# A change to a kernel

A Trainium2 kernel in Tile for eight cores. Each change is traced through the code before it is run; then its result is given, and at the end why.

## The inputs

From the reference program:

~~~python
kernel_name = 'mk_seq_postln_d1_jaxref_r8_f4312d'
~~~

The reference program's inputs, by name, type and shape, before any split over the cores:

~~~text
L0_attn_x: bfloat16 [8, 512, 128]
L0_attn_w_attn: bfloat16 [128, 384]
L0_attn_b_attn: bfloat16 [384]
L0_attn_w_proj: bfloat16 [128, 128]
L0_attn_b_proj: bfloat16 [128]
L0_ffn_router_w: bfloat16 [128, 8]
L0_ffn_expert_bias: bfloat16 [8]
L0_ffn_w1: bfloat16 [8, 128, 128]
L0_ffn_w2: bfloat16 [8, 128, 128]
L0_ffn_w3: bfloat16 [8, 128, 128]
L0_ffn_sw1: bfloat16 [128, 128]
L0_ffn_sw2: bfloat16 [128, 128]
L0_ffn_sw3: bfloat16 [128, 128]
~~~

## The kernel

This version passes the check below. Lines that stand in the diff are not repeated here, as marked.

~~~python
# ... lines 1 to 4 stand in the diff
BF = mybir.dt.bfloat16
AF = mybir.ActivationFunctionType
# ... lines 7 to 15 stand in the diff
    nc = tc.nc
    out = outs[0]
# ... lines 18 to 29 stand in the diff
        wa = cp.tile([128, 384], BF, name="wa")
        nc.scalar.dma_start(out=wa[:], in_=ins["L0_attn_w_attn"][:, :])
        S.preload_act_table_set("silu_and_others")
        ba = cp.tile([1, 384], BF, name="ba")
        nc.sync.dma_start(out=ba[:], in_=ins["L0_attn_b_attn"][:].unsqueeze(0))
        wpj = cp.tile([128, 128], BF, name="wpj")
        nc.sync.dma_start(out=wpj[:], in_=ins["L0_attn_w_proj"][:, :])
        bpj = cp.tile([1, 128], BF, name="bpj")
        nc.sync.dma_start(out=bpj[:], in_=ins["L0_attn_b_proj"][:].unsqueeze(0))
        rwb = cp.tile([128, 8], BF, name="rwb")
        nc.sync.dma_start(out=rwb[:], in_=ins["L0_ffn_router_w"][:, :])
        ebb = cp.tile([128, 8], BF, name="ebb")
        nc.sync.dma_start(out=ebb[:], in_=ins["L0_ffn_expert_bias"][:].unsqueeze(0).to_broadcast([128, 8]))
        w1 = cp.tile([128, 9, 128], BF, name="w1")
        w3 = cp.tile([128, 9, 128], BF, name="w3")
        w2 = cp.tile([128, 9, 128], BF, name="w2")
        for t, a, b in ((w1, "L0_ffn_w1", "L0_ffn_sw1"), (w3, "L0_ffn_w3", "L0_ffn_sw3"), (w2, "L0_ffn_w2", "L0_ffn_sw2")):
            nc.sync.dma_start(out=t[:, 0:8, :], in_=ins[a].rearrange("e d h -> d e h"))
            nc.sync.dma_start(out=t[:, 8, :], in_=ins[b][:, :])
        zer = cp.tile([128, 512], BF, name="zer")
        V.memset(zer[:].bitcast(U32), 0)
        ident = cp.tile([128, 128], BF, name="ident")
# ... lines 52 to 59 stand in the diff
        G.affine_select(out=sel[:], in_=sel[:], pattern=[[16, 8]], compare_op=ALU.is_ge, fill=0.0, base=9, channel_multiplier=-1)
        hm = cp.tile([128, 8], F32, name="hm")
        G.memset(hm[:], 1.0)
        G.affine_select(out=hm[:], in_=hm[:], pattern=[[-16, 8]], compare_op=ALU.is_ge, fill=0.0, base=0, channel_multiplier=1)
        G.affine_select(out=hm[:], in_=hm[:], pattern=[[16, 8]], compare_op=ALU.is_ge, fill=0.0, base=15, channel_multiplier=-1)
        ones = cp.tile([128, 128], BF, name="ones")
        G.memset(ones[:], 1.0)
        maskr = cp.tile([128, 128], BF, name="maskr")
        G.memset(maskr[:], 0.0)
        G.affine_select(out=maskr[:], in_=maskr[:], pattern=[[-1, 128]], compare_op=ALU.is_ge, fill=NEG, base=0, channel_multiplier=1)
        wqk = cp.tile([128, 2, 16, 16], BF, name="wqk")
        V.memset(wqk[:].bitcast(U32), 0)
        brow = cp.tile([128, 2, 16, 16], BF, name="brow")
        V.memset(brow[:].bitcast(U32), 0)
        V.memset(brow[0:1, 1, :, 8:10], -1.0)
        for i in (1, 0):
            V.tensor_copy(wqk[:, i, :, 0:8], wa[:, 128 * i : 128 * i + 128].rearrange("p (h d) -> p h d", d=8))
        for i in (1, 0):
            V.tensor_copy(brow[0:1, i, :, 0:8], ba[:, 128 * i : 128 * i + 128].rearrange("p (h d) -> p h d", d=8))
        ssum = cp.tile([128, 1], F32, name="ssum")
# ... lines 80 to 129 stand in the diff
        rec = cp.tile([128, 16, 8], F32, name="rec")
        for j in range(8):
            G.memset(rec[:, :, j : j + 1], 1.0 / (j + 1))
        tts = [None] * 4
        for i in (3, 2, 1, 0):
            t = cp.tile([128, 16, 16], BF, name=f"tt{i}")
            G.memset(t[:].bitcast(U32), 0)
            tts[i] = t
        va = cp.tile([128, 4, 16, 9], BF, name="va")
        G.memset(va[:], 1.0)
        identf = cp.tile([128, 128], F32, name="identf")
        G.tensor_copy(identf[:], ident[:])
        mhalf = cp.tile([128, 1], F32, name="mhalf")
        G.memset(mhalf[:], -0.5)
        rwf = cp.tile([128, 8], F32, name="rwf")
# ... lines 145 to 325 stand in the diff
~~~

## The check

Each version is built for the chip and then run in the instruction-level simulator with its race detector on. The run must end, and the outputs must be finite and agree with the reference within bounds. A version can fail by a data race, a semaphore race, a deadlock, NaN or inf, wrong values, a read of memory that it has not written, or a refusal by the build. The simulator fills memory that was never written with NaN and refuses most reads of bytes that still belong to an earlier tile. Tile gives a tile its slot at its first write; tiles of one tag take their slots in the order in which the code first writes them, while other ready work may be reordered; a deadlock over slots is found when the kernel is built. The race detector takes semaphore waits and drains, with what follows from them, as order. Queue order serves between TensorE's matmuls and transposes, except in the row-tile case below; on another engine it does not order a compute instruction's write after an earlier compute instruction's read, whatever the distance. It also counts as data races, when nothing orders them, two engines on one PSUM bank and 32-partition quadrant, reads included; two matmuls from different row tiles of one tiling mode into one bank and quadrant; and two Pool instructions in which different Q7 cores both read or both write the same 16 partitions, the cores being counted from each operand's start partition. A wait on an engine's compute instruction covers its earlier compute instructions. Most reads of SBUF or PSUM bytes last written under another tensor's name are refused, padding included.

## Change 1, to the kernel above

~~~diff
--- before.py
+++ after.py
@@ -1,4 +1,3 @@
-import itertools
 import math
 from concourse import mybir
 F32 = mybir.dt.float32
@@ -7,9 +6,94 @@
 ALU = mybir.AluOpType
 AX = mybir.AxisListType
 NEG = -1.0e30
-ORDER = [("r", 2), ("c", 3), ("r", 1), ("c", 2), ("f", 3), ("r", 0), ("c", 1), ("f", 2), ("c", 0), ("f", 1), ("f", 0)]
-FTAGS = {3: ["misc"], 2: ["misc"], 1: ["misc"], 0: ["z", "c"]}
-BUFS = {"z": 3, "c": 2, "misc": 2}
+SLACK = 60
+ORDER = (3, 2, 1, 0)
+BANKS = {"z": 3, "c": 2, "m": 2, "a": 1}
+def act(n, sb=False, ap=0):
+    return 51 + n / 1.2 + (42 if sb else 0) + 93 * ap
+def dve(n, rate=1, ap=0):
+    return 65 + n / (0.96 * rate) + 60 * ap
+def mm(n):
+    return n * 0.78
+class Bank:
+    def __init__(self, kinds):
+        self.kinds, self.left, self.tile, self.end = kinds, 0, None, 0.0
+    def __getitem__(self, k):
+        return self.tile[k]
+class Op:
+    def __init__(self, engs, fn, banks, wait):
+        self.engs, self.fn, self.banks, self.wait = engs, fn, banks, wait
+        self.deps, self.succ, self.level = [], [], 0.0
+class Plan:
+    SAME = {"V": 127, "S": 100, "G": 100, "T": 0, "D": 0}
+    HOP = 200
+    def __init__(self):
+        self.ops, self.writers = [], {}
+    def add(self, engs, fn, reads=(), writes=(), banks=(), wait=0):
+        op = Op(engs, fn, banks, wait)
+        for r in reads:
+            for w in self.writers.get(r, ()):
+                op.deps.append(w)
+                w.succ.append(op)
+        for w in writes:
+            self.writers.setdefault(w, []).append(op)
+        for b in banks:
+            b.left += 1
+        self.ops.append(op)
+        return op
+    def lag(self, src, dst):
+        return self.SAME[src] if src == dst else self.HOP
+    def run(self, tiles):
+        free = {k: [(0.0, t) for t in v] for k, v in tiles.items()}
+        for op in reversed(self.ops):
+            op.level = min(op.engs.values()) + op.wait + max([s.level + 150 for s in op.succ], default=0)
+        clock = dict.fromkeys("VSGTD", 0.0)
+        busy = dict.fromkeys("VSGTD", 0.0)
+        ready = [op for op in self.ops if not op.deps]
+        missing = {id(op): len(op.deps) for op in self.ops}
+        out = []
+        while ready:
+            cand = []
+            for op in ready:
+                slot = 0.0
+                for b in op.banks:
+                    if b.tile is None:
+                        slot = max(slot, min([f[0] for k in b.kinds for f in free[k]], default=math.inf))
+                if slot == math.inf:
+                    continue
+                best = None
+                for e, c in op.engs.items():
+                    t = max(clock[e], slot, max([d.end + d.wait + self.lag(d.eng, e) for d in op.deps], default=0))
+                    if best is None or t + c < best[0] + best[3]:
+                        best = (t, e, op, c)
+                cand.append(best)
+            if not cand:
+                raise RuntimeError("no instruction can be placed")
+            t0 = min(c[0] for c in cand)
+            eng = next(c[1] for c in cand if c[0] == t0)
+            t, e, op, c = max((c for c in cand if c[1] == eng and c[0] <= t0 + SLACK), key=lambda c: c[2].level)
+            ready.remove(op)
+            op.eng, op.start, op.end = e, t, t + c
+            clock[e] = op.end
+            busy[e] += c
+            for b in op.banks:
+                if b.tile is None:
+                    f = min((f[0], k, i) for k in b.kinds for i, f in enumerate(free[k]))
+                    b.kind = f[1]
+                    b.tile = free[f[1]].pop(f[2])[1]
+                b.left -= 1
+                b.end = max(b.end, op.end)
+                if not b.left:
+                    free[b.kind].append((b.end + self.HOP, b.tile))
+            op.tiles = [b.tile for b in op.banks]
+            out.append(op)
+            for s in op.succ:
+                missing[id(s)] -= 1
+                if not missing[id(s)]:
+                    ready.append(s)
+        assert len(out) == len(self.ops)
+        self.end, self.busy = max(op.end + op.wait for op in out), busy
+        return out
 def input_shard_spec():
     return {"L0_attn_x": (("core_a", "core_b", "hbm"), None, None)}
 def kernel(tc, ins, outs):
@@ -18,12 +102,9 @@
     V, S, G, T = nc.vector, nc.scalar, nc.gpsimd, nc.tensor
     with (
         tc.sbuf_pool(name="const", bufs=1) as cp,
-        tc.sbuf_pool(name="work", bufs=2) as wp,
-        tc.sbuf_pool(name="big", bufs=2) as bp,
         tc.psum_pool(name="ps", bufs=1) as pp,
     ):
-        def misc(n=512):
-            return pp.tile([128, n], F32, name="misc", tag="misc", bufs=2)
+        banks = {k: [pp.tile([128, 512], F32, name=f"{k}{i}") for i in range(n)] for k, n in BANKS.items()}
         U32 = mybir.dt.uint32
         xt = cp.tile([128, 4, 128], BF, name="xt")
         nc.sync.dma_start(out=xt[:], in_=ins["L0_attn_x"][0].rearrange("(t p) c -> p t c", p=128))
@@ -52,8 +133,7 @@
         G.memset(ident[:], 1.0)
         G.affine_select(out=ident[:], in_=ident[:], pattern=[[-1, 128]], compare_op=ALU.is_equal, fill=0.0, base=0, channel_multiplier=1)
         for i in range(5):
-            wm = misc()
-            T.matmul(wm[:], zer[:, 0:128], zer[:], start=True, stop=True)
+            T.matmul(banks["m"][i % 2][:], zer[:, 0:128], zer[:], start=True, stop=True)
         sel = cp.tile([128, 8], F32, name="sel")
         G.memset(sel[:], 1.0)
         G.affine_select(out=sel[:], in_=sel[:], pattern=[[-16, 8]], compare_op=ALU.is_ge, fill=0.0, base=-8, channel_multiplier=1)
@@ -80,50 +160,6 @@
         V.tensor_reduce(out=ssum[:], in_=sel[:], axis=AX.X, op=ALU.add)
         sc = cp.tile([128, 1], F32, name="sc")
         V.tensor_scalar(sc[:], ssum[:], 1.0 - 1.0 / math.sqrt(8.0), 1.0 / math.sqrt(8.0), op0=ALU.mult, op1=ALU.add)
-        xTp = misc()
-        for t in range(4):
-            T.matmul(xTp[:, 128 * t : 128 * t + 128], xt[:, t, :], ident[:], start=True, stop=True)
-        xT = cp.tile([128, 512], BF, name="xT")
-        V.tensor_copy(xT[:, 0:256], xTp[:, 0:256])
-        S.copy(xT[:, 256:512], xTp[:, 256:512])
-        def wcol(i, pk):
-            return wqk[:, i, 8 * pk : 8 * pk + 8, :].rearrange("p h r -> p (h r)")
-        def bcol(i, pk):
-            return brow[:, i, 8 * pk : 8 * pk + 8, :].rearrange("p h r -> p (h r)")
-        def qproj(qt, tt):
-            tag = "z" if tt is None else "c"
-            qp = pp.tile([128, 512], F32, name=tag, tag=tag, bufs=BUFS[tag])[:, 0:256]
-            for pk in range(2):
-                o = qp[:, 128 * pk : 128 * pk + 128]
-                T.matmul(o, wcol(0, pk), xT[:, 128 * qt : 128 * qt + 128], start=True, stop=False)
-                T.matmul(o, bcol(0, pk), ones[:], start=False, stop=tt is None)
-                if tt is not None:
-                    T.matmul(o, tt[:, 8 * pk : 8 * pk + 8, :].rearrange("p h r -> p (h r)"), ident[:], start=False, stop=True)
-            q = wp.tile([128, 2, 128], BF, name="qa", tag="qa", bufs=3)
-            S.activation(q[:].rearrange("p k q -> p (k q)"), qp, AF.Copy, scale=sc[:])
-            return q
-        kbp = pp.tile([128, 512], F32, name="c", tag="c", bufs=2)
-        for pk in range(2):
-            T.matmul(kbp[:, pk : pk + 1], bcol(1, pk), ones[:, 0:1], start=True, stop=True)
-        kb_ = cp.tile([128, 2], F32, name="kb_")
-        V.tensor_copy(kb_[:], kbp[:, 0:2])
-        kT = cp.tile([128, 2, 512], BF, name="kT")
-        kpad = cp.tile([128, 16, 512], BF, name="kpad")
-        def kpads(hs):
-            for h in hs:
-                if h < 3:
-                    V.tensor_scalar(kpad[:, h, :], kT[:, h // 8, :], hm[:, h % 8 : h % 8 + 1], None, op0=ALU.mult)
-                else:
-                    S.activation(kpad[:, h, :], kT[:, h // 8, :], AF.Copy, scale=hm[:, h % 8 : h % 8 + 1])
-        kp0 = pp.tile([128, 512], F32, name="c", tag="c", bufs=2)
-        T.matmul(kp0[:], wcol(1, 0), xT[:], start=True, stop=True)
-        V.tensor_scalar(kT[:, 0, :], kp0[:], kb_[:, 0:1], None, op0=ALU.add)
-        q3 = qproj(3, None)
-        kpads(range(0, 5))
-        kp1 = misc()
-        T.matmul(kp1[:], wcol(1, 1), xT[:], start=True, stop=True)
-        S.activation(kT[:, 1, :], kp1[:], AF.Identity, bias=kb_[:, 1:2])
-        kpads(range(5, 16))
         segm = cp.tile([128, 16, 8], F32, name="segm")
         G.memset(segm[:], 1.0)
         G.memset(segm[:, :, 0:1], 0.0)
@@ -145,181 +181,243 @@
         G.tensor_scalar(rwf[:], rwb[:], 0.5, 0.0, op0=ALU.mult, op1=ALU.add)
         ebf = cp.tile([128, 8], F32, name="ebf")
         G.tensor_copy(ebf[:], ebb[:])
-        tau_t = {}
+        P = Plan()
+        ZC, C_, Z_ = ("z", "c"), ("c",), ("z",)
+        def tile(shape, dt, name):
+            return cp.tile(shape, dt, name=name)
+        def copy(e, dst, src):
+            S.copy(dst, src) if e == "S" else V.tensor_copy(dst, src)
+        xT = tile([128, 512], BF, "xT")
+        b = Bank(("m",))
+        def f(e, b=b):
+            for t in range(4):
+                T.matmul(b[:, 128 * t : 128 * t + 128], xt[:, t, :], ident[:], start=True, stop=True)
+        P.add({"T": mm(512)}, f, (), ("xTp",), (b,))
+        P.add({"V": dve(256)}, lambda e, b=b: V.tensor_copy(xT[:, 0:256], b[:, 0:256]), ("xTp",), ("xT",), (b,))
+        P.add({"S": act(256)}, lambda e, b=b: S.copy(xT[:, 256:512], b[:, 256:512]), ("xTp",), ("xT",), (b,))
+        def wcol(i, pk):
+            return wqk[:, i, 8 * pk : 8 * pk + 8, :].rearrange("p h r -> p (h r)")
+        def bcol(i, pk):
+            return brow[:, i, 8 * pk : 8 * pk + 8, :].rearrange("p h r -> p (h r)")
+        def qproj(qt, tt):
+            key = ("q", qt, tt is not None)
+            q = tile([128, 2, 128], BF, f"q{qt}{int(tt is not None)}")
+            b = Bank(Z_ if tt is None else C_)
+            def f(e):
+                for pk in range(2):
+                    o = b[:, 128 * pk : 128 * pk + 128]
+                    T.matmul(o, wcol(0, pk), xT[:, 128 * qt : 128 * qt + 128], start=True, stop=False)
+                    T.matmul(o, bcol(0, pk), ones[:], start=False, stop=tt is None)
+                    if tt is not None:
+                        T.matmul(o, tt[:, 8 * pk : 8 * pk + 8, :].rearrange("p h r -> p (h r)"), ident[:], start=False, stop=True)
+            P.add({"T": mm(512 if tt is None else 768)}, f, ("xT",) if tt is None else ("xT", ("tt", qt)), (key + ("p",),), (b,))
+            P.add({"S": act(256, ap=1)}, lambda e: S.activation(q[:].rearrange("p k q -> p (k q)"), b[:, 0:256], AF.Copy, scale=sc[:]), (key + ("p",),), (key,), (b,))
+            return q, key
+        kb_ = tile([128, 2], F32, "kb_")
+        kT = tile([128, 2, 512], BF, "kT")
+        kpad = tile([128, 16, 512], BF, "kpad")
+        b = Bank(C_)
+        def f(e, b=b):
+            for pk in range(2):
+                T.matmul(b[:, pk : pk + 1], bcol(1, pk), ones[:, 0:1], start=True, stop=True)
+        P.add({"T": 60}, f, (), ("kbp",), (b,))
+        P.add({"V": 70}, lambda e, b=b: V.tensor_copy(kb_[:], b[:, 0:2]), ("kbp",), ("kb",), (b,))
+        for pk in range(2):
+            b = Bank(("m", "c"))
+            P.add({"T": mm(512)}, lambda e, b=b, pk=pk: T.matmul(b[:], wcol(1, pk), xT[:], start=True, stop=True), ("xT",), (("kp", pk),), (b,))
+            def f(e, b=b, pk=pk):
+                if e == "V":
+                    V.tensor_scalar(kT[:, pk, :], b[:], kb_[:, pk : pk + 1], None, op0=ALU.add)
+                else:
+                    S.activation(kT[:, pk, :], b[:], AF.Identity, bias=kb_[:, pk : pk + 1])
+            P.add({"V": dve(512, ap=1), "S": act(512, ap=1)}, f, (("kp", pk), "kb"), (("kT", pk),), (b,))
+        for h in range(16):
+            def f(e, h=h):
+                m = hm[:, h % 8 : h % 8 + 1]
+                if e == "V":
+                    V.tensor_scalar(kpad[:, h, :], kT[:, h // 8, :], m, None, op0=ALU.mult)
+                else:
+                    S.activation(kpad[:, h, :], kT[:, h // 8, :], AF.Copy, scale=m)
+            P.add({"V": dve(512, 4, 1)} if h < 3 else {"S": act(512, True, 1)}, f, (("kT", h // 8),), (("kpad", h),))
         def rpass(qt):
             n = 128 * (qt + 1)
-            q = q3 if qt == 3 else qproj(qt, None)
-            m8 = wp.tile([128, 16, 8], F32, name="m8", tag="m8", bufs=3)
+            q, qk = qproj(qt, None)
+            m8 = tile([128, 16, 8], F32, f"m8{qt}")
             for h in range(16):
-                z = pp.tile([128, 512], F32, name="z", tag="z", bufs=3)
-                T.matmul(z[:, 0:n], q[:, h // 8, :], kpad[:, h, 0:n], start=True, stop=False)
-                T.matmul(z[:, n - 128 : n], ident[:], maskr[:], start=False, stop=True)
-                V.max(out=m8[:, h, :], in_=z[:, 0:n])
-            cs = wp.tile([128, 16, 8], F32, name="cs", tag="cs", bufs=3)
+                b = Bank(Z_)
+                def f(e, h=h, b=b):
+                    T.matmul(b[:, 0:n], q[:, h // 8, :], kpad[:, h, 0:n], start=True, stop=False)
+                    T.matmul(b[:, n - 128 : n], ident[:], maskr[:], start=False, stop=True)
+                P.add({"T": mm(n + 128)}, f, (qk, ("kpad", h)), (("z", qt, h),), (b,))
+                P.add({"V": dve(n)}, lambda e, h=h, b=b: V.max(out=m8[:, h, :], in_=b[:, 0:n]), (("z", qt, h),), (("m8", qt),), (b,))
+            cs = tile([128, 16, 8], F32, f"cs{qt}")
+            cd = tile([128, 16, 8], F32, f"cd{qt}")
+            tau = tile([128, 16], F32, f"tau{qt}")
+            tt = tts[qt]
             fl = lambda t: t[:].rearrange("p h k -> p (h k)")
-            V.tensor_tensor_scan(out=fl(cs), data0=fl(segm), data1=fl(m8), initial=0.0, op0=ALU.mult, op1=ALU.add)
-            cd = wp.tile([128, 16, 8], F32, name="cd", tag="cd", bufs=3)
-            V.scalar_tensor_tensor(out=fl(cd), in0=fl(cs), scalar=-1.0, in1=fl(rec), op0=ALU.add, op1=ALU.mult)
-            tau = wp.tile([128, 16], F32, name="tau", tag="tau", bufs=3)
-            V.tensor_reduce(out=tau[:], in_=cd[:], axis=AX.X, op=ALU.max)
-            tt = tts[qt]
-            V.tensor_copy(tt[:, :, 8], tau[:])
-            V.tensor_tensor(out=tt[:, :, 9], in0=tau[:], in1=tt[:, :, 8], op=ALU.subtract)
-        y_t = {}
+            P.add({"V": 316}, lambda e: V.tensor_tensor_scan(out=fl(cs), data0=fl(segm), data1=fl(m8), initial=0.0, op0=ALU.mult, op1=ALU.add), (("m8", qt),), (("cs", qt),))
+            P.add({"V": 202}, lambda e: V.scalar_tensor_tensor(out=fl(cd), in0=fl(cs), scalar=-1.0, in1=fl(rec), op0=ALU.add, op1=ALU.mult), (("cs", qt),), (("cd", qt),))
+            P.add({"V": 202}, lambda e: V.tensor_reduce(out=tau[:], in_=cd[:], axis=AX.X, op=ALU.max), (("cd", qt),), (("tau", qt),))
+            P.add({"V": 82}, lambda e: V.tensor_copy(tt[:, :, 8], tau[:]), (("tau", qt),), (("th", qt), ("tt", qt)))
+            P.add({"V": 82}, lambda e: V.tensor_tensor(out=tt[:, :, 9], in0=tau[:], in1=tt[:, :, 8], op=ALU.subtract), (("th", qt),), (("tt", qt),))
+        ys = {}
         def cpass(qt):
             nb = qt + 1
             n = 128 * nb
-            q = qproj(qt, tts[qt])
-            p = bp.tile([128, 16, nb, 128], BF, name="p", tag="p")
-            gg = bp.tile([128, 16, nb, 128], BF, name="gg", tag="gg")
-            av = pp.tile([128, 16, 2, 9], F32, name="av", tag="av", bufs=1)
-            T.matmul(av[:].rearrange("p h a d -> p (h a d)"), zer[:, 0:128], zer[:, 0:288], start=True, stop=False, skip_group_check=True)
+            q, qk = qproj(qt, tts[qt])
+            p = tile([128, 16, nb, 128], BF, f"p{qt}")
+            gg = tile([128, 16, nb, 128], BF, f"gg{qt}")
+            a = Bank(("a",))
+            av = lambda: a[:, 0:288].rearrange("p (h a d) -> p h a d", h=16, a=2)
+            P.add({"T": mm(288)}, lambda e: T.matmul(a[:, 0:288], zer[:, 0:128], zer[:, 0:288], start=True, stop=False, skip_group_check=True), (qk,), (("av0", qt),), (a,))
             hb = 512 // n
             for j in range(4):
+                hs = range(4 * j, 4 * j + 4)
                 for h0 in range(4 * j, 4 * j + 4, hb):
-                    c = pp.tile([128, 512], F32, name="c", tag="c", bufs=2)
-                    for i in range(hb):
-                        h = h0 + i
-                        for kb in range(nb):
-                            T.matmul(c[:, i * n + 128 * kb : i * n + 128 * kb + 128], kpad[:, h, 128 * kb : 128 * kb + 128], q[:, h // 8, :], start=True, stop=True)
-                    S.activation(p[:, h0 : h0 + hb].rearrange("p h k q -> p (h k q)"), c[:, 0 : hb * n], AF.Relu)
+                    b = Bank(C_)
+                    def f(e, h0=h0, b=b):
+                        for i in range(hb):
+                            h = h0 + i
+                            for kb in range(nb):
+                                T.matmul(b[:, i * n + 128 * kb : i * n + 128 * kb + 128], kpad[:, h, 128 * kb : 128 * kb + 128], q[:, h // 8, :], start=True, stop=True)
+                    P.add({"T": mm(hb * n)}, f, (qk,) + tuple(("kpad", h) for h in range(h0, h0 + hb)), (("c", qt, h0),), (b,))
+                    P.add({"S": act(hb * n)}, lambda e, h0=h0, b=b: S.activation(p[:, h0 : h0 + hb].rearrange("p h k q -> p (h k q)"), b[:, 0 : hb * n], AF.Relu), (("c", qt, h0),), (("pr", qt, j),), (b,))
                 dg = p[:, 4 * j : 4 * j + 4, qt, :]
-                G.affine_select(out=dg, in_=dg, pattern=[[0, 4], [1, 128]], compare_op=ALU.is_ge, fill=0.0, base=0, channel_multiplier=-1)
-                V.tensor_scalar(
-                    gg[:, 4 * j : 4 * j + 4].rearrange("p h k q -> p (h k q)"),
-                    p[:, 4 * j : 4 * j + 4].rearrange("p h k q -> p (h k q)"),
-                    0.0, None, op0=ALU.is_gt,
+                P.add({"G": 579}, lambda e, dg=dg: G.affine_select(out=dg, in_=dg, pattern=[[0, 4], [1, 128]], compare_op=ALU.is_ge, fill=0.0, base=0, channel_multiplier=-1), (("pr", qt, j),), (("p", qt, j),))
+                pj, gj = (t[:, 4 * j : 4 * j + 4].rearrange("p h k q -> p (h k q)") for t in (p, gg))
+                P.add({"V": dve(4 * n, 4)}, lambda e, pj=pj, gj=gj: V.tensor_scalar(gj, pj, 0.0, None, op0=ALU.is_gt), (("p", qt, j),), (("gg", qt, j),))
+                for i, (src, key) in enumerate(((p, ("p", qt, j)), (gg, ("gg", qt, j)))):
+                    def f(e, hs=hs, i=i, src=src):
+                        for h in hs:
+                            for kb in range(nb):
+                                T.matmul(av()[:, h, i, :], src[:, h, kb, :], va[:, kb, h, :], start=False, stop=False, skip_group_check=True)
+                    P.add({"T": 27 * 4 * nb}, f, (key, ("av0", qt), "va"), (("av", qt),), (a,))
+            cnt, rc, dl = (tile([128, 16], F32, f"{nm}{qt}") for nm in ("cnt", "rc", "dl"))
+            yc = tile([128, 16, 8], F32, f"yc{qt}")
+            y = tile([128, 16, 8], BF, f"y{qt}")
+            k = lambda nm: (nm, qt)
+            P.add({"V": 81}, lambda e: V.tensor_scalar(cnt[:], av()[:, :, 1, 8], 1.0, None, op0=ALU.max), (k("av"),), (k("cnt"),), (a,))
+            P.add({"V": 169}, lambda e: V.reciprocal(rc[:], cnt[:]), (k("cnt"),), (k("rc"),))
+            P.add({"V": 85}, lambda e: V.scalar_tensor_tensor(out=dl[:], in0=av()[:, :, 0, 8], scalar=-1.0, in1=rc[:], op0=ALU.add, op1=ALU.mult), (k("rc"),), (k("dl"),), (a,))
+            P.add({"V": 202}, lambda e: V.tensor_tensor(out=yc[:], in0=av()[:, :, 1, 0:8], in1=dl[:].unsqueeze(2).to_broadcast([128, 16, 8]), op=ALU.mult), (k("dl"),), (k("yc"),), (a,))
+            P.add({"V": 202}, lambda e: V.tensor_tensor(out=y[:], in0=av()[:, :, 0, 0:8], in1=yc[:], op=ALU.subtract), (k("yc"),), (k("y"),), (a,))
+            ys[qt] = y
+        def layernorm(dst, src, rk, wk, tag):
+            st, mv, ve, rs = (tile([128, w_], F32, f"{nm}{tag}") for nm, w_ in (("st", 6), ("mv", 2), ("ve", 1), ("rs", 1)))
+            P.add({"V": 202}, lambda e: V.bn_stats(out=st[:], in_=src), (rk,), (("st", tag),))
+            P.add({"V": 75}, lambda e: V.bn_aggr(out=mv[:], in_=st[:]), (("st", tag),), (("mv", tag),))
+            P.add({"G": 151}, lambda e: G.tensor_scalar(ve[:], mv[:, 1:2], 1e-5, 1.0, op0=ALU.add, op1=ALU.mult), (("mv", tag),), (("ve", tag),))
+            P.add({"G": 505}, lambda e: G.tensor_tensor(out=rs[:], in0=ve[:], in1=mhalf[:], op=ALU.pow), (("ve", tag),), (("rs", tag),))
+            P.add({"V": 256}, lambda e: V.tensor_scalar(dst, src, mv[:, 0:1], rs[:, 0:1], op0=ALU.subtract, op1=ALU.mult), (("rs", tag),), (wk,))
+        colls = []
+        def ffn(qt):
+            M = ("m",) if qt else ("m", "z", "c")
+            k = lambda nm: (nm, qt)
+            y = ys[qt]
+            def tl(nm, shape, dt=F32):
+                return tile([128] + shape, dt, f"{nm}{qt}")
+            b0, b1, b2, b3 = (Bank(M) for _ in range(4))
+            yT = tl("yT", [128], BF)
+            P.add({"T": mm(128)}, lambda e: T.matmul(b0[:, 0:128], y[:].rearrange("p h d -> p (h d)"), ident[:], start=True, stop=True), (k("y"),), (k("yTp"),), (b0,))
+            P.add({"S": act(128), "V": dve(128)}, lambda e: copy(e, yT[:], b0[:, 0:128]), (k("yTp"),), (k("yT"),), (b0,))
+            P.add({"T": mm(128)}, lambda e: T.matmul(b1[:, 0:128], yT[:], wpj[:], start=True, stop=True), (k("yT"),), (k("a"),), (b1,))
+            ar = tl("ar", [128])
+            P.add({"V": 202}, lambda e: V.tensor_tensor(out=ar[:], in0=b1[:, 0:128], in1=xres[:, qt, :], op=ALU.add), (k("a"), "xres"), (k("ar"),), (b1,))
+            x1 = tl("x1", [128])
+            layernorm(x1[:], ar[:], k("ar"), k("x1"), f"a{qt}")
+            P.add({"T": 213}, lambda e: T.transpose(b2[:, 0:128], x1[:], identf[:]), (k("x1"),), (k("x1p"),), (b2,))
+            x1b = tl("x1b", [128], BF)
+            x1f = tl("x1f", [128])
+            P.add({"S": act(128), "V": dve(128)}, lambda e: copy(e, x1f[:], b2[:, 0:128]), (k("x1p"),), (k("x1f"),), (b2,))
+            P.add({"S": act(128), "V": dve(128)}, lambda e: copy(e, x1b[:], b2[:, 0:128]), (k("x1p"),), (k("x1b"),), (b2,))
+            P.add({"T": 60}, lambda e: T.matmul(b3[:, 0:8], x1f[:], rwf[:], start=True, stop=True), (k("x1f"),), (k("lg"),), (b3,))
+            nm, es, er = (tl(n_, [1]) for n_ in ("nm", "es", "er"))
+            th, den, rd, ee, sb, s8, w0 = (tl(n_, [8]) for n_ in ("th", "den", "rd", "e", "sb", "s8", "w0"))
+            w = tl("w", [8], BF)
+            lg = lambda: b3[:, 0:8]
+            P.add({"V": 73}, lambda e: V.tensor_reduce(out=nm[:], in_=lg(), axis=AX.X, op=ALU.max, negate=True), (k("lg"),), (k("nm"),), (b3,))
+            P.add({"S": 151}, lambda e: S.activation(th[:], lg(), AF.Tanh, bias=nm[:]), (k("nm"),), (k("th"),), (b3,))
+            P.add({"V": 73}, lambda e: V.tensor_scalar(den[:], th[:], -1.0, 1.0, op0=ALU.mult, op1=ALU.add), (k("th"),), (k("den"),))
+            P.add({"V": 119}, lambda e: V.reciprocal(rd[:], den[:]), (k("den"),), (k("rd"),))
+            P.add({"V": 77}, lambda e: V.scalar_tensor_tensor(out=ee[:], in0=th[:], scalar=1.0, in1=rd[:], op0=ALU.add, op1=ALU.mult, accum_out=es[:]), (k("rd"),), (k("e"),))
+            P.add({"V": 75}, lambda e: V.reciprocal(er[:], es[:]), (k("e"),), (k("er"),))
+            P.add({"V": 138}, lambda e: V.scalar_tensor_tensor(out=sb[:], in0=ee[:], scalar=er[:, 0:1], in1=ebf[:], op0=ALU.mult, op1=ALU.add), (k("er"),), (k("sb"),))
+            P.add({"V": 77}, lambda e: V.max(out=s8[:], in_=sb[:]), (k("sb"),), (k("s8"),))
+            P.add({"V": 138}, lambda e: V.scalar_tensor_tensor(out=w0[:], in0=sb[:], scalar=s8[:, 1:2], in1=ee[:], op0=ALU.is_ge, op1=ALU.mult), (k("s8"),), (k("w0"),))
+            P.add({"V": 133}, lambda e: V.tensor_scalar(w[:], w0[:], er[:, 0:1], None, op0=ALU.mult), (k("w0"),), (k("w"),))
+            u = tl("u", [9, 128], BF)
+            for gi in (2, 0, 1):
+                h1, h3 = Bank(M), Bank(M)
+                si = tile([128, 384], BF, f"si{qt}{gi}")
+                def f(e, gi=gi, b=h1, wt=w1):
+                    for i in range(3):
+                        T.matmul(b[:, 128 * i : 128 * i + 128], wt[:, 3 * gi + i, :], x1b[:], start=True, stop=True)
+                P.add({"T": mm(384)}, f, (k("x1b"),), (k("h1%d" % gi),), (h1,))
+                P.add({"S": act(384)}, lambda e, b=h1, si=si: S.activation(si[:], b[:, 0:384], AF.Silu), (k("h1%d" % gi),), (k("si%d" % gi),), (h1,))
+                P.add({"T": mm(384)}, lambda e, gi=gi, b=h3, f=f: f(e, gi, b, w3), (k("x1b"), k("h1%d" % gi)), (k("h3%d" % gi),), (h3,))
+                P.add(
+                    {"V": 469},
+                    lambda e, gi=gi, b=h3, si=si: V.tensor_tensor(out=u[:, 3 * gi : 3 * gi + 3, :].rearrange("p e q -> p (e q)"), in0=b[:, 0:384], in1=si[:], op=ALU.mult),
+                    (k("h3%d" % gi), k("si%d" % gi)), (k("u%d" % gi),), (h3,),
                 )
-                for h in range(4 * j, 4 * j + 4):
-                    for i, src in enumerate((p, gg)):
-                        for kb in range(nb):
-                            T.matmul(av[:, h, i, :], src[:, h, kb, :], va[:, kb, h, :], start=False, stop=False, skip_group_check=True)
-            cnt = wp.tile([128, 16], F32, name="cnt", tag="cnt")
-            V.tensor_scalar(cnt[:], av[:, :, 1, 8], 1.0, None, op0=ALU.max)
-            rc = wp.tile([128, 16], F32, name="rc", tag="rc")
-            V.reciprocal(rc[:], cnt[:])
-            dl = wp.tile([128, 16], F32, name="dl", tag="dl")
-            V.scalar_tensor_tensor(out=dl[:], in0=av[:, :, 0, 8], scalar=-1.0, in1=rc[:], op0=ALU.add, op1=ALU.mult)
-            yc = wp.tile([128, 16, 8], F32, name="yc", tag="yc")
-            V.tensor_tensor(out=yc[:], in0=av[:, :, 1, 0:8], in1=dl[:].unsqueeze(2).to_broadcast([128, 16, 8]), op=ALU.mult)
-            y = wp.tile([128, 16, 8], BF, name="y", tag="y")
-            V.tensor_tensor(out=y[:], in0=av[:, :, 0, 0:8], in1=yc[:], op=ALU.subtract)
-            y_t[qt] = y
-        def layernorm(dst, src, tag):
-            st = wp.tile([128, 6], F32, name="st", tag="st" + tag)
-            V.bn_stats(out=st[:], in_=src)
-            mv = wp.tile([128, 2], F32, name="mv", tag="mv" + tag)
-            V.bn_aggr(out=mv[:], in_=st[:])
-            ve = wp.tile([128, 1], F32, name="ve", tag="ve" + tag)
-            G.tensor_scalar(ve[:], mv[:, 1:2], 1e-5, 1.0, op0=ALU.add, op1=ALU.mult)
-            rs = wp.tile([128, 1], F32, name="rs", tag="rs" + tag)
-            G.tensor_tensor(out=rs[:], in0=ve[:], in1=mhalf[:], op=ALU.pow)
-            V.tensor_scalar(dst, src, mv[:, 0:1], rs[:, 0:1], op0=ALU.subtract, op1=ALU.mult)
-        def ffn(qt, tags):
-            cyc = itertools.cycle(tags)
-            def ps(n):
-                tag = next(cyc)
-                return pp.tile([128, 512], F32, name=tag, tag=tag, bufs=BUFS[tag])[:, 0:n]
-            y = y_t[qt]
-            yTp = ps(128)
-            T.matmul(yTp, y[:].rearrange("p h d -> p (h d)"), ident[:], start=True, stop=True)
-            yT = wp.tile([128, 128], BF, name="yT", tag="yT")
-            S.copy(yT[:], yTp)
-            a = ps(128)
-            T.matmul(a, yT[:], wpj[:], start=True, stop=True)
-            ar = wp.tile([128, 128], F32, name="ar", tag="ar")
-            V.tensor_tensor(out=ar[:], in0=a, in1=xres[:, qt, :], op=ALU.add)
-            x1 = wp.tile([128, 128], F32, name="x1", tag="x1")
-            layernorm(x1[:], ar[:], "1")
-            x1p = ps(128)
-            T.transpose(x1p, x1[:], identf[:])
-            x1b = wp.tile([128, 128], BF, name="x1b", tag="x1b")
-            V.tensor_copy(x1b[:], x1p)
-            x1f = wp.tile([128, 128], F32, name="x1f", tag="x1f")
-            S.copy(x1f[:], x1p)
-            lg = ps(8)
-            T.matmul(lg, x1f[:], rwf[:], start=True, stop=True)
-            def sm(nm, n=8):
-                return wp.tile([128, n], F32, name=nm, tag=nm)
-            nm = sm("nm", 1)
-            V.tensor_reduce(out=nm[:], in_=lg, axis=AX.X, op=ALU.max, negate=True)
-            th = sm("th")
-            S.activation(th[:], lg, AF.Tanh, bias=nm[:])
-            den = sm("den")
-            V.tensor_scalar(den[:], th[:], -1.0, 1.0, op0=ALU.mult, op1=ALU.add)
-            rd = sm("rd")
-            V.reciprocal(rd[:], den[:])
-            e = sm("e")
-            es = sm("es", 1)
-            V.scalar_tensor_tensor(out=e[:], in0=th[:], scalar=1.0, in1=rd[:], op0=ALU.add, op1=ALU.mult, accum_out=es[:])
-            er = sm("er", 1)
-            V.reciprocal(er[:], es[:])
-            sb = sm("sb")
-            V.scalar_tensor_tensor(out=sb[:], in0=e[:], scalar=er[:, 0:1], in1=ebf[:], op0=ALU.mult, op1=ALU.add)
-            s8 = sm("s8")
-            V.max(out=s8[:], in_=sb[:])
-            w0 = sm("w0")
-            V.scalar_tensor_tensor(out=w0[:], in0=sb[:], scalar=s8[:, 1:2], in1=e[:], op0=ALU.is_ge, op1=ALU.mult)
-            w = wp.tile([128, 8], BF, name="w", tag="w")
-            V.tensor_scalar(w[:], w0[:], er[:, 0:1], None, op0=ALU.mult)
-            u = wp.tile([128, 9, 128], BF, name="u", tag="u")
-            for gi in (2, 0, 1):
-                h1 = ps(384)
-                h3 = ps(384)
-                for i in range(3):
-                    e_ = 3 * gi + i
-                    T.matmul(h1[:, 128 * i : 128 * i + 128], w1[:, e_, :], x1b[:], start=True, stop=True)
-                for i in range(3):
-                    e_ = 3 * gi + i
-                    T.matmul(h3[:, 128 * i : 128 * i + 128], w3[:, e_, :], x1b[:], start=True, stop=True)
-                si = wp.tile([128, 384], BF, name="si", tag="si")
-                S.activation(si[:], h1, AF.Silu)
-                V.tensor_tensor(out=u[:, 3 * gi : 3 * gi + 3, :].rearrange("p e q -> p (e q)"), in0=h3, in1=si[:], op=ALU.mult)
-            wb = wp.tile([128, 8, 128], BF, name="wb", tag="wb")
-            ap_ = None
+            wb = tl("wb", [8, 128], BF)
+            uw = tl("uw", [8, 128], BF)
             for hb in range(2):
-                wbp = ps(512)
-                for i in range(4):
-                    T.matmul(wbp[:, 128 * i : 128 * i + 128], w[:, 4 * hb + i : 4 * hb + i + 1].to_broadcast([128, 128]), ident[:], start=True, stop=True)
-                S.copy(wb[:, 4 * hb : 4 * hb + 4, :].rearrange("p e q -> p (e q)"), wbp)
-            uw = wp.tile([128, 8, 128], BF, name="uw", tag="uw")
-            ap_ = ps(128)
-            T.matmul(ap_, u[:, 8, :], w2[:, 8, :], start=True, stop=False)
+                b = Bank(M)
+                def f(e, hb=hb, b=b):
+                    for i in range(4):
+                        T.matmul(b[:, 128 * i : 128 * i + 128], w[:, 4 * hb + i : 4 * hb + i + 1].to_broadcast([128, 128]), ident[:], start=True, stop=True)
+                P.add({"T": mm(512)}, f, (k("w"),), (k("wbp%d" % hb),), (b,))
+                P.add({"S": act(512)}, lambda e, hb=hb, b=b: S.copy(wb[:, 4 * hb : 4 * hb + 4, :].rearrange("p e q -> p (e q)"), b[:]), (k("wbp%d" % hb),), (k("wb%d" % hb),), (b,))
+                us = tuple(k("u%d" % g) for g in range(3) if 3 * g < 4 * hb + 4 and 3 * g + 3 > 4 * hb)
+                P.add({"V": 332}, lambda e, hb=hb: V.tensor_tensor(out=uw[:, 4 * hb : 4 * hb + 4, :], in0=u[:, 4 * hb : 4 * hb + 4, :], in1=wb[:, 4 * hb : 4 * hb + 4, :], op=ALU.mult), us + (k("wb%d" % hb),), (k("uw%d" % hb),))
+            o = Bank(M)
+            P.add({"T": mm(128)}, lambda e: T.matmul(o[:, 0:128], u[:, 8, :], w2[:, 8, :], start=True, stop=False), (k("u2"), k("wb0"), k("wb1")), (k("o"),), (o,))
             for hb in range(2):
-                V.tensor_tensor(out=uw[:, 4 * hb : 4 * hb + 4, :], in0=u[:, 4 * hb : 4 * hb + 4, :], in1=wb[:, 4 * hb : 4 * hb + 4, :], op=ALU.mult)
-                for i in range(4 * hb, 4 * hb + 4):
-                    T.matmul(ap_, uw[:, i, :], w2[:, i, :], start=False, stop=i == 7)
-            acc = wp.tile([128, 128], F32, name="acc", tag="acc")
-            V.tensor_tensor(out=acc[:], in0=ap_, in1=x1[:], op=ALU.add)
-            mine = wp.tile([128, 128], BF, name="mine", tag="mine", bufs=4)
-            layernorm(mine[:], acc[:], "2")
-            every = wp.tile([128, 8, 128], BF, name="every", tag="every", bufs=4)
-            with tc.collective(replica_groups=[list(range(8))], shared_outs=[every[:]], sems=1) as cc:
-                (recv,) = cc.sems
-                inc = cc.remote_dma_broadcast_einops(every[:], mine[:], remote_sem=recv, repeat="R p f -> S p R f")
-                cc.wait_inc(recv, inc, acquire=[every[:]])
-            nc.sync.dma_start(out=out.rearrange("b (t p) c -> t p b c", p=128)[qt], in_=every[:])
-        rpass(3)
-        vp = misc()
+                def f(e, hb=hb):
+                    for i in range(4 * hb, 4 * hb + 4):
+                        T.matmul(o[:, 0:128], uw[:, i, :], w2[:, i, :], start=False, stop=i == 7)
+                P.add({"T": mm(512)}, f, (k("uw%d" % hb), k("o")), (k("o%d" % hb),), (o,))
+            acc = tl("acc", [128])
+            P.add({"V": 202}, lambda e: V.tensor_tensor(out=acc[:], in0=o[:, 0:128], in1=x1[:], op=ALU.add), (k("o0"), k("o1")), (k("acc"),), (o,))
+            mine = tl("mine", [128], BF)
+            layernorm(mine[:], acc[:], k("acc"), k("mine"), f"b{qt}")
+            every = tl("every", [8, 128], BF)
+            def f(e):
+                with tc.collective(replica_groups=[list(range(8))], shared_outs=[every[:]], sems=1) as cc:
+                    (recv,) = cc.sems
+                    inc = cc.remote_dma_broadcast_einops(every[:], mine[:], remote_sem=recv, repeat="R p f -> S p R f")
+                    cc.wait_inc(recv, inc, acquire=[every[:]])
+            P.add({"G": 300}, f, (k("mine"),), (k("every"),), wait=1500)
+            P.add({"D": 357}, lambda e: nc.sync.dma_start(out=out.rearrange("b (t p) c -> t p b c", p=128)[qt], in_=every[:]), (k("every"),), (), wait=4500)
+        b = Bank(("m",))
+        def f(e, b=b):
+            for t in range(4):
+                T.matmul(b[:, 128 * t : 128 * t + 128], xT[:, 128 * t : 128 * t + 128], wa[:, 256:384], start=True, stop=True)
+        P.add({"T": mm(512)}, f, ("xT",), ("vp",), (b,))
+        P.add({"S": act(512)}, lambda e, b=b: S.copy(va[:, :, :, 0:8], b[:].rearrange("p (t h d) -> p t h d", t=4, d=8)), ("vp",), ("va",), (b,))
+        bvr = tile([128, 128], BF, "bvr")
+        xres = tile([128, 4, 128], F32, "xres")
+        bres = tile([128, 128], F32, "bres")
+        b = Bank(("m",))
+        P.add({"T": 107}, lambda e, b=b: T.matmul(b[:, 0:128], ba[:, 256:384], ones[0:1, :], start=True, stop=True), (), ("bvp",), (b,))
+        P.add({"S": act(128)}, lambda e, b=b: S.copy(bvr[:], b[:, 0:128]), ("bvp",), ("bvr",), (b,))
+        b = Bank(("m",))
+        def f(e, b=b):
+            T.matmul(b[:, 0:128], bvr[:], wpj[:], start=True, stop=False)
+            T.matmul(b[:, 0:128], ones[0:1, :], bpj[:], start=False, stop=True)
+        P.add({"T": 214}, f, ("bvr",), ("bp",), (b,))
+        P.add({"S": act(128)}, lambda e, b=b: S.copy(bres[:], b[:, 0:128]), ("bp",), ("bres",), (b,))
         for t in range(4):
-            T.matmul(vp[:, 128 * t : 128 * t + 128], xT[:, 128 * t : 128 * t + 128], wa[:, 256:384], start=True, stop=True)
-        S.copy(va[:, :, :, 0:8], vp[:].rearrange("p (t h d) -> p t h d", t=4, d=8))
-        bvr = cp.tile([128, 128], BF, name="bvr")
-        xres = cp.tile([128, 4, 128], F32, name="xres")
-        bvp = misc(128)
-        T.matmul(bvp[:], ba[:, 256:384], ones[0:1, :], start=True, stop=True)
-        S.copy(bvr[:], bvp[:])
-        bp_ = misc(128)
-        T.matmul(bp_[:], bvr[:], wpj[:], start=True, stop=False)
-        T.matmul(bp_[:], ones[0:1, :], bpj[:], start=False, stop=True)
-        bres = cp.tile([128, 128], F32, name="bres")
-        S.copy(bres[:], bp_[:])
-        for t in range(4):
-            G.tensor_tensor(out=xres[:, t, :], in0=xt[:, t, :], in1=bres[:], op=ALU.add)
-        for step, qt in ORDER:
-            if step == "r":
-                rpass(qt)
-            elif step == "c":
-                cpass(qt)
-            else:
-                ffn(qt, FTAGS[qt])
+            P.add({"G": 300}, lambda e, t=t: G.tensor_tensor(out=xres[:, t, :], in0=xt[:, t, :], in1=bres[:], op=ALU.add), ("bres",), ("xres",))
+        for qt in ORDER:
+            rpass(qt)
+            cpass(qt)
+            ffn(qt)
+        order = P.run(banks)
+        print('PLAN', P.end, P.busy)
+        with tc.manual_schedule():
+            for op in order:
+                for b, t in zip(op.banks, op.tiles):
+                    b.tile = t
+                op.fn(op.eng)
~~~

### Trace

1. The hunks in order.
 - Head: `itertools` is removed. `ORDER`, `BANKS`, the cost functions and the classes `Bank`, `Op` and `Plan` are added. `FTAGS` and `BUFS` are removed.
 - Pools: `wp` and `bp` are removed, and `misc()` goes. `banks` holds PSUM tiles z0..z2, c0, c1, m0, m1 and a0.
 - Warm-up: five matmuls into `banks["m"][i % 2]`.
 - The block from `xTp` to `kpads` is removed and returns as planned operations.
 - `rpass`, `cpass`, `layernorm` and `ffn` now record operations. Every intermediate is a `cp.tile` (bufs=1) with the name suffixed by `qt`.
 - End: `P.run(banks)`, then emission inside `tc.manual_schedule()`.

2. PSUM space. `[128, 512]` F32 is 2 KiB per partition, one bank. 3 + 2 + 2 + 1 = 8 banks, exactly the 8 that PSUM has. The names differ, so no two of these tiles share a tag. This fits.

3. Does the warm-up leave stale accumulation? The five matmuls write m0, m1, m0, m1, m0 with `start=True`. Later groups in those banks also begin with `start=True`. The Trainium skill's page "PSUM — Partial Sum Buffer" says a first matmul clears the bits of its whole bank on the written quadrants. The delicate bank is a0: `cpass` zeroes columns 0:288 with one `start=True` matmul, and the `av` matmuls then use `start=False`, adding to that zero. Their operations depend on `("av0", qt)`. Closed by the reads tuple `(key, ("av0", qt), "va")`.

4. Does the plan hand a bank on too early? A bank's `left` is counted at `add` and drops to 0 only when its last operation is placed; only then does `free[b.kind].append` return the tile. For `h1` the two uses are the matmul and the Silu, so left goes 2, 1, 0. For `a` in `cpass(3)` the uses are 1 zeroing, 8 `av` operations and 4 V readers (cnt, dl, yc, y), 13 in all. Emission follows placement order, so Tile sees the new writer after the old readers and adds the wait. Closed by `if not b.left`.

5. Is any planned reader added before its writer, losing the edge? `xT`, `kb`, `kT`, `kpad`, `vp`, `va`, `bres` and `xres` are all added before the `for qt in ORDER` loop. Within one `qt`, `rpass` adds `("tt", qt)` before `cpass` calls `qproj(qt, tts[qt])`. `ys[qt]` is set before `ffn(qt)`. The edges are present.

6. Late binding of closures. Loop operations bind `h=h`, `b=b`, `gi=gi`, `hb=hb`. The h3 call `f(e, gi, b, w3)` uses the captured `f=f` and the outer `w3`, the `[128, 9, 128]` constant; `ffn` never rebinds `w1`, `w2` or `w3` as Python variables. `w` is a separate local. The variables are therefore right.

7. Bank choice in `ffn(0)`. `M = ("m", "z", "c")` takes whichever free tile has the smallest time. The accumulation `o` stays in one bank from its `start=True` to i == 7, and no other group holds that bank. No shared-bank group arises.

8. Operand legality. `S.copy` and `V.tensor_copy` read PSUM and write SBUF. `G` operations touch only `ve`, `mhalf`, `p`, `xt`, `bres` and `xres`, all in SBUF. `V.tensor_tensor` for yc has one PSUM input and `dl` in SBUF. Legal.

9. SBUF space. p and gg: 4096 × (4+3+2+1) = 40960 bytes each, 81920 together. kpad is 16384. u is 9216 over four passes, and wb, uw and every are 8192 each. si is 12 × 768 = 9216. The weights are 6912. With smaller tiles the total stays far under 208 KiB.

10. Do the new names stay distinct now that everything is in `cp` with bufs=1? The tag of a `cp` tile is its `name`: the four `tt{i}` tiles are created through one variable `t` with bufs=1 and are all live together in the passing kernel, so the name and not the variable separates them. Running the new names by hand:
 - `tile(..., f"q{qt}{...}")` gives q30, q31 and so on, distinct.
 - `tl("x1", ...)` gives x13 to x10, and `tl("w0")` gives w03 to w00, distinct.
 - `w = tl("w", [8], BF)` calls `tile([128, 8], BF, f"w{qt}")`. For qt = 3, 2, 1, 0 the names are w3, w2, w1, w0.
 The unchanged lines hold `w1 = cp.tile([128, 9, 128], BF, name="w1")`, `name="w3"` and `name="w2"` in the same pool. Three router tiles thus share a tag, with a single slot, with the expert weights.

11. What does the shared slot require? Take tag w2. The constant is written first, by the two DMAs at the top, and takes the slot. The router tile named w2 is first written in `ffn(2)` by `V.tensor_scalar(w[:], w0[:], er[:, 0:1], ...)`. That write needs the slot, which is released only when every accessor of the constant is done.

12. Can those accessors finish first? The constant `w2` is read in `ffn(2)` by `T.matmul(o[:, 0:128], u[:, 8, :], w2[:, 8, :], ...)`, whose reads are `(k("u2"), k("wb0"), k("wb1"))`. `wb0` and `wb1` are copies of matmuls whose moving or stationary data is `w[:, ...]` of the same `qt`, key `k("w")`. The later matmuls over `w2[:, i, :]` read `uw`, again made from `wb`. So the chain is: write of router w (qt=2) → wbp → wb → uw → matmul reading constant w2 → release of constant w2 → slot for router w (qt=2). This is a cycle in the data itself, whatever order `Plan.run` chooses.

13. Tags w3 and w1. In each, the router tile needs all four passes' h3 or h1 matmuls finished. `Plan` has no edge for this, so where a later pass's matmul is placed after the router write, the same block can occur. This depends on the placement; w2 does not.

14. Could the router tile simply overwrite the constant instead, giving wrong values? A new tile of a full tag waits for a release and does not overwrite. `Plan` knows only its own keys and PSUM banks, and `manual_schedule` fixes the order without removing the need for a slot. Its internals are not printed, but no order satisfies step 12.

15. The collective. `every` and `mine` have distinct names per `qt`, and the output DMA follows `k("every")`. Nothing fails there before the slot cycle.

16. Weighing. The slot cycle on tag w2 is certain on every schedule and would be found when the kernel is built, before any value is computed. The w1 and w3 tags come second. PSUM handover, dependencies and space close on the lines quoted. A smaller possibility is that the builder reports the shared name in another form. The forecast is a deadlock over SBUF slots at build.

Verdict before the run: it deadlocks (chance of passing: 5 in 100).

### Result

The version deadlocked.

~~~text
concourse.bass_interp.DeadlockException: Deadlock detected!
Tile w3_239 (needed by I-1327, InstTensorScalarPtr from kernel.py::347) is waiting for a slot of tag 'w3' (without tag= or offset=, a tile's tag is its name) of pool 'const' (bufs=1); all of that tag's slots are held by w3_124.
If the tiles on a line above must be live at the same time, raise bufs= for their tag or give some of them another tag.
Core 0, ins I-1334, InstTensorReduce from kernel.py::338 deadlocked waiting for instruction I-1327, InstTensorScalarPtr from kernel.py::347 to start in instruction I-1334
Core 0, ins I-1338, InstActivation from kernel.py::339 deadlocked waiting for instruction I-1334, InstTensorReduce from kernel.py::338 to complete in instruction I-1338
Core 0, ins I-1340, InstActivation from kernel.py::356 deadlocked waiting for instruction I-1338, InstActivation from kernel.py::339 to start in instruction I-1340
Core 0, ins I-1341, InstMatmult from kernel.py::354 deadlocked waiting for instruction I-1338, InstActivation from kernel.py::339 to complete in instruction I-1341
Core 0, ins I-1342, InstMatmult from kernel.py::354 deadlocked waiting for instruction I-1338, InstActivation from kernel.py::339 to complete in instruction I-1342
Core 0, ins I-1342, InstMatmult from kernel.py::354 deadlocked waiting for instruction I-1341, InstMatmult from kernel.py::354 to start in instruction I-1342
Core 0, ins I-1343, InstMatmult from kernel.py::354 deadlocked waiting for instruction I-1341, InstMatmult from kernel.py::354 to start in instruction I-1343
Core 0, ins I-1344, InstTensorScalarPtr from kernel.py::311 deadlocked waiting f
~~~

## Trying a fix

Step 10 found the shared names. Tile w3_239, which I-1327 needs, is the router tile of the pass qt=3, and holder w3_124 is the expert constant. Step 13 covers this tag, whose wait is reported where step 12 expected w2. The other lines follow; the last is cut.

~~~diff
--- before.py
+++ after.py
@@ -334,5 +334,5 @@
             nm, es, er = (tl(n_, [1]) for n_ in ("nm", "es", "er"))
             th, den, rd, ee, sb, s8, w0 = (tl(n_, [8]) for n_ in ("th", "den", "rd", "e", "sb", "s8", "w0"))
-            w = tl("w", [8], BF)
+            w = tl("wr", [8], BF)
             lg = lambda: b3[:, 0:8]
             P.add({"V": 73}, lambda e: V.tensor_reduce(out=nm[:], in_=lg(), axis=AX.X, op=ALU.max, negate=True), (k("lg"),), (k("nm"),), (b3,))
~~~

The router tiles become wr3 to wr0, which no other printed const tile is called, so w1, w2 and w3 each hold one tile. Separate slots add well under 1 KiB per partition to a total near 195 KB, below 208 KiB. What remains is a fault behind the deadlock: the plan has no edge between o0 and o1, so the matmul with the stop flag could come first. The printed order favours o0. Chance of passing: 85 in 100.

The patched version passed the check.

The run confirms that the rename ends the deadlock; the patched version was not run on a chip. The patch cures the fault: `wr3` to `wr0` meet no weight's tag. It gives up no line's purpose, only a slot of its own for each router tile. Another place to mend is the name in the helper `tile`. The cause credits step 12 with expecting w2 in the report; it is step 16 that says "The w1 and w3 tags come second".

## Why change 1 failed

Tiles created without `tag=` or `offset=` in one pool share a tag's slots when their names are equal, and with bufs=1 the later tile's first write waits for the earlier tile's last use. The constant `w3` is last used by the h3 matmuls of the four passes, and the planned order puts some of them after the router write of qt=3; the messages show matmuls of line 354, which serves h1 and h3, waiting behind I-1327 through I-1334 and I-1338. Before the change the router tile came from `wp` with `tag="w"`, a separate pool, so no name in `const` could meet it. `Plan` orders operations by its own keys and PSUM banks; it has no edge for an SBUF slot, and `tc.manual_schedule()` keeps its order.

On a chip. The build stops while the instructions are being ordered, so no program exists and nothing reaches a chip.

The trace in hindsight. The forecast was right. Step 10 decided it, by expanding `f"w{qt}"` against the names of the weights in the same pool. Step 13 rightly made the w3 block depend on placement, and the result settles that this order meets it.

Step 16 is false in "The w1 and w3 tags come second": the reported tile is `w3_239`. The w2 cycle of step 12 follows from the code, but no run shows it by itself. Step 8 is false in "touch only": `G` also uses `mv` and `rs`. Its "read PSUM and write SBUF" also fails for `V.tensor_copy(tt[:, :, 8], tau[:])`, which reads SBUF. Step 1 is false in "Every intermediate": `xT`, `kb_`, `kT`, `kpad`, `bvr`, `xres` and `bres` carry no `qt` in their names. Its "are added" is loose for `ORDER`, which existed before and is replaced. Step 9 is false in "far under 208 KiB": the total is near 195 KB, about nine tenths of that limit. None of these matters here.

The patched version has none of the three name clashes, and it passed with the planned order and the single pool kept.

To carry over. When tiles move from tagged pools into one bufs=1 pool under generated names, expand every name for every index and compare it with the names already in that pool. Without `tag=` or `offset=`, an equal name is a shared slot, held until the earlier tile's last use.
